# A change to a kernel

A Trainium2 kernel in raw Bass. Each change is traced through the code before it is run; then its result is given, and at the end why.

## The inputs

From the reference program:

~~~python
kernel_name = 'mk_decoder_preln_d2_seqx_r8_1fea44'
~~~

The reference program's inputs, by name, type and shape:

~~~text
x: float32 [4, 256, 256]
ctx_1024: float32 [4, 256, 128]
L0_attn_Wq: float32 [256, 256]
L0_attn_Wk: float32 [64, 256]
L0_attn_Wv: float32 [64, 256]
L0_attn_Wo: float32 [256, 256]
L0_xattn_in_proj_w: float32 [256, 128]
L0_xattn_conv_w: float32 [256, 1, 4]
L0_xattn_conv_b: float32 [256]
L0_xattn_x_proj_w: float32 [40, 256]
L0_xattn_dt_proj_w: float32 [256, 8]
L0_xattn_dt_proj_b: float32 [256]
L0_xattn_A_log: float32 [256, 16]
L0_xattn_D: float32 [256]
L0_ffn_gate_w: float32 [704, 256]
L0_ffn_up_w: float32 [704, 256]
L0_ffn_down_w: float32 [256, 704]
L0_ffn_gate_s: float32 [704]
L0_ffn_up_s: float32 [704]
L0_ffn_down_s: float32 [256]
L1_attn_w_qkv: float32 [3072, 256]
L1_attn_w_o: float32 [256, 2048]
L1_attn_qn_g: float32 [128]
L1_attn_qn_b: float32 [128]
L1_attn_kn_g: float32 [128]
L1_attn_kn_b: float32 [128]
L1_xattn_in_proj_w: float32 [256, 128]
L1_xattn_conv_w: float32 [256, 4]
L1_xattn_conv_b: float32 [256]
L1_xattn_x_proj_w: float32 [40, 256]
L1_xattn_dt_proj_w: float32 [256, 8]
L1_xattn_dt_proj_b: float32 [256]
L1_xattn_A_log: float32 [256, 16]
L1_xattn_D: float32 [256]
L1_ffn_Wr: float32 [32, 256]
L1_ffn_br: float32 [32]
L1_ffn_W1: float32 [32, 128, 256]
L1_ffn_W2: float32 [32, 256, 128]
L1_ffn_Ws1: float32 [256, 256]
L1_ffn_Ws2: float32 [256, 256]
~~~

## The kernel

This version passes the check below. Parts that the changes do not touch are left out, as marked.

~~~python
from contextlib import ExitStack
import concourse.bass as bass
import numpy as np
from concourse import mybir
F32 = mybir.dt.float32
BF16 = mybir.dt.bfloat16
F32R = mybir.dt.float32r
I32 = mybir.dt.int32
ALU = mybir.AluOpType
ACT = mybir.ActivationFunctionType
AX = mybir.AxisListType
P = 128
B, S, HID = 4, 256, 256
T = B * S
NT = T // P
HC = HID // P
DM, DI, DS, DC, DR = 128, 256, 16, 4, 8
DT = DI // P
H0, KV0, D0, WIN0 = 8, 2, 32, 64
REP0 = H0 // KV0
NQK0 = (H0 + KV0) * D0
NQKV0 = NQK0 + KV0 * D0
SCORE0 = 256.0 / (D0 ** 0.5) / 30.0
SOFTCAP = 30.0
W0 = P + WIN0
INTER = 704
NI = (INTER + P - 1) // P
H1, KV1, D1 = 16, 4, 128
REP1 = H1 // KV1
NQ1, NK1 = H1 * D1, KV1 * D1
E, G, KG, K, M, SH = 32, 8, 4, 6, 128, 256
EPG = E // G
ROUTE_SCALE = 2.5
SB_LOADS = 2
WRING = 4
PK_IN = 0
PK_CW = PK_IN + DI
PK_CB = PK_CW + DC * DI
PK_DB = PK_CB + DT
# ... lines 40 to 46 stand in the diff
def mlen(i):
    return min(P, INTER - i * P)
class Chain:
    def __init__(self, eng, sem):
        self.eng, self.sem, self.n = eng, sem, 0
    def step(self, ins):
        self.n += 1
        ins.then_inc(self.sem, 1)
        return self.n
    def wait(self, mark=None):
        self.eng.wait_ge(self.sem, self.n if mark is None else mark)
    def link(self, ins):
        self.step(ins)
        self.wait()
def build(nc, io, out):
    ctx = ExitStack()
    with ctx:
        def sb(name, shape, dt=F32):
            return ctx.enter_context(nc.sbuf_tensor(name, shape, dt))
        def sem(name):
            return ctx.enter_context(nc.semaphore(name))
        X = sb("X", [P, NT, HID])
        H = sb("H", [P, NT, HID])
        hT = sb("hT", [P, HC, T])
        ctxp = sb("ctxp", [P, B, S + DC - 1])
        pkb = sb("pkb", [P, PK_N])
        pk = [pkb, pkb]
        skip = sb("skip", [P, 2, DT])
        dtw = [sb(f"dtw{l}", [DR, DI]) for l in range(2)]
        LW = [pk[l][:, PK_CW:PK_CW + DC * DI].rearrange("p (k n) -> p k n", k=DC) for l in range(2)]
        scan_base = nc.sbuf_base
        DEL = sb("DEL", [P, DT, T])
        DU = sb("DU", [P, DT, T])
        ACC = sb("ACC", [P, DT, T])
        U = ACC
        dA = [sb(f"dA{s}", [P, DT, T]) for s in range(2)]
        hS = [sb(f"hS{s}", [P, DT, T]) for s in range(2)]
        BCb = [sb(f"BCb{s}", [P, 2, T]) for s in range(SB_LOADS)]
        def split(name, place, shape):
            return nc.alloc_sbuf_tensor_at(name, shape, F32R, offset=scan_base + place * DT * T * 4)
        hTh, hTl = split("hTh", 0, [P, HC, T]), split("hTl", 1, [P, HC, T])
        MHh, MHl = split("MHh", 2, [P, 2, T]), split("MHl", 3, [P, 2, T])
        Wh, Wl = split("Wh", 4, [P, WRING, 512]), split("Wl", 5, [P, WRING, 512])
        negA = sb("negA", [P, DT * DS])
        cbh = sb("cbh", [P, DT])
        ident = sb("ident", [P, P])
        identb = sb("identb", [P, P], BF16)
        mask0 = sb("mask0", [P, W0 + P], BF16)
        mask1 = sb("mask1", [P, 3 * P], BF16)
        tabs = sb("tabs", [P, 6, 2, D1])
        lnst = sb("lnst", [P, NT, 6])
        lnmv = sb("lnmv", [P, NT, 2])
        lnve = sb("lnve", [P, NT])
        lnrs = sb("lnrs", [P, NT])
        mhalf = sb("mhalf", [P, NT])
        WA = sb("WA", [P, H1 * HID])
        WGU = WA[:, 0:HC * 2 * INTER].rearrange("p (c n) -> p c n", c=HC)
        WO1 = WA[:, 0:H1 * HID].rearrange("p (h n) -> p h n", h=H1)
        fsc = sb("fsc", [P, 3, NI])
        dsc = sb("dsc", [P, HID])
        WB = sb("WB", [P, HC, NQ1 + 2 * NK1])
        WQKV0 = WB[:, 0, 0:HC * NQKV0].rearrange("p (c n) -> p c n", c=HC)
        WO0 = WB[:, 0, HC * NQKV0:HC * NQKV0 + HC * HID].rearrange("p (c n) -> p c n", c=HC)
        WE = [WB[:, 0, 512 * s:512 * s + 512] for s in range(WRING)]
        WS = [WB[:, 1, 512 * s:512 * s + 512] for s in range(2)]
        WRT = WB[:, 1, 1024:1024 + HC * E].rearrange("p (c e) -> p c e", c=HC)
        BR = WB[0:E, 1, 1024 + HC * E:1024 + HC * E + 1]
        wmean = sb("wmean", [P, HC, H1 + KV1])
        arena = sb("arena", [P, 48 * 256])
        kb = 256
        def ar(k0, n):
            return arena[:, int(k0 * kb):int(k0 * kb) + n]
        Q0 = ar(0, NT * NQKV0).rearrange("p (t n) -> p t n", t=NT)
        RA = ar(12, NT * NQK0).rearrange("p (t n) -> p t n", t=NT)
        RB = ar(22, NT * NQK0).rearrange("p (t n) -> p t n", t=NT)
        SQ0 = ar(12, NT * NQKV0)
# ... lines 123 to 182 left out
        bc_dram = nc.dram_tensor("bc_dram", [2, DS, 2, T], F32, kind="Internal").ap()
# ... lines 184 to 189 left out
        names = """act_chain dve_chain pool_chain init lw_ready conv_mm conv_tanh u_ready xdbl_mm xdbl_copied bc_stored
            dtpre_mm sp_abs sp_exp sp_ln delta_ready du_ready acc_ready da_cols_zero da_ready dbu_ready scan_done c_dve c_pool ssm_acc
            ln_mv ln_rstd ln_h ln_tr_mm ln_tr_act ln_tr_dve qkv0_mm qkv0_copied rope0_cos rope0_sin rope0_add rope0_mean rope0_rot rope0_sq rope0_rs rope0_done v0_ready k4_ready tr0_mm tr0_copied
            s0_mm s0_tanh s0_exp pv0_mm pv0_copied pv0_tr at0_den at0_ready a_tr_mm a_tr_act a_tr_dve o0_mm x_new fsc_ready gate_tanh gate_y gate_mm nega_exp nega_ready pt0_fill
            f_mm f_tanh f_hid fd_mm wdn_ready w1_mean w1_centered tabs_ready job_mm job_sq job_rot job_sum job_rstd job_add job_rope
# ... lines 195 to 208 left out
        def _(sp):
# ... lines 210 to 221 left out
            def load_bc(g):
                sp.wait_ge(s["bc_stored"], 16 * (g // DS + 1))
# ... lines 224 to 227 left out
                src = bc_dram[g // DS, g % DS].rearrange("r t -> (r t)").partition_broadcast(P)
# ... lines 229 to 240 left out
            for g in range(SB_LOADS, DS):
# ... lines 242 to 247 left out
            for g in range(DS, 2 * DS):
                load_bc(g)
            sp.wait_ge(s["job_mm"], len(JOB))
# ... lines 251 to 256 left out
                sp.dma_start(WE[e], io["we"][e]).then_inc(ld_we[e], 16)
            sp.wait_ge(s["gate_stored"], 16)
            for e in range(WRING):
                sp.dma_start(GB[e], gate_dram[e].partition_broadcast(P)).then_inc(ld_gb[e], 16)
            with sp.Fori(1, E // WRING, 1) as i:
                for k in range(WRING):
                    sp.wait_ge(s["m_lo"], WRING * i + (k - WRING + 3))
                    sp.dma_start(WE[k], io["we"][bass.ds(WRING * i + k, 1)].rearrange("a p n -> (a p) n")).then_inc(ld_we[k], 16)
                    sp.dma_start(GB[k], gate_dram[bass.ds(WRING * i + k, 1)].rearrange("a t -> (a t)").partition_broadcast(P)).then_inc(ld_gb[k], 16)
            for hf in range(2):
                sp.wait_ge(s["x_new"], XN_GATE1 + 1 + hf)
                sp.dma_start(outr[:, 4 * hf:4 * hf + 4, :], X[:, 4 * hf:4 * hf + 4, :]).then_inc(s["out_done"], 16)
            sp.wait_ge(s["out_done"], 32)
        @block.gpsimd
        def _(pool):
            gp = nc.gpsimd
            ch = Chain(pool, s["pool_chain"])
            gp.memset(mhalf[:], -0.5).then_inc(s["init"], 1)
            floor = float(np.exp(np.float32(-SOFTCAP)))
            gp.memset(PT0[0][:, :, 0, W0:S], floor).then_inc(s["pt0_fill"], 1)
            gp.memset(PT0[0][:, :, 1, 0:P], floor).then_inc(s["pt0_fill"], 1)
            pool.wait_ge(s["init"], 1)
            def ln_rstd(L):
                for hf in range(2):
                    z = slice(4 * hf, 4 * hf + 4)
                    pool.wait_ge(s["ln_mv"], NT * L + 4 * hf + 4)
                    ch.link(gp.tensor_scalar(lnve[:, z], lnmv[:, z, 1], 1e-5, None, ALU.add))
                    gp.tensor_tensor(lnrs[:, z], lnve[:, z], mhalf[:, z], ALU.pow).then_inc(s["ln_rstd"], 1)
            def zero_cols(l, slot):
                if slot == 0:
                    pool.wait_ge(s["bc_stored"], 16 * (l + 1))
                    pool.wait_ge(s["dtpre_mm"], DT * (l + 1))
                else:
                    pool.wait_ge(s["delta_ready"], l + 1)
                gp.memset(dA[slot][:].rearrange("p d (b s) -> p (d b) s", b=B)[:, :, 0:1], 0.0).then_inc(s["da_cols_zero"], 1)
            def ssm_step(l, n):
                g = DS * l + n
                h = hS[g % 2]
                cb = BCb[g % SB_LOADS][:, 1, :]
                if n in C_ON_DVE[l]:
                    pool.wait_ge(s["c_dve"], c_step(g)[1])
                else:
                    pool.wait_ge(s["scan_done"], g + 1)
                    pool.wait_ge(ld_bc[g % SB_LOADS], 16 * (g // SB_LOADS + 1))
                    gp.tensor_tensor(h[:], h[:], cb.unsqueeze(1).broadcast_to([P, DT, T]), ALU.mult).then_inc(s["c_pool"], 1)
                    pool.wait_ge(s["c_pool"], c_step(g)[1])
                if n == 0:
                    pool.wait_ge(s["acc_ready"], l + 1)
                if g:
                    pool.wait_ge(s["ssm_acc"], g)
                gp.tensor_tensor(ACC[:], ACC[:], h[:], ALU.add).then_inc(s["ssm_acc"], 1)
            ln_rstd(0)
            zero_cols(0, 0)
            pool.wait_ge(s["qkv0_copied"], NT)
            pool.wait_ge(ld["rope0"], 32)
            for hf in range(2):
                for x in range(2):
                    pick = lambda a, y: tb0(a)[:, :, hf, :].rearrange("p b (n d) -> p b n d", d=D0)[:, :, :, 16 * y:16 * y + 16]
                    sn = sin0[:, hf, :].rearrange("p (n d) -> p n d", d=D0)[:, :, 16 * x:16 * x + 16]
                    gp.tensor_tensor(pick(RB, x), pick(QK0, 1 - x), sn.unsqueeze(1).broadcast_to([P, B, H0 + KV0, 16]),
                                     ALU.mult).then_inc(s["rope0_sin"], 1)
                    if hf == 0 and x == 1:
                        zero_cols(0, 1)
            pool.wait_ge(s["rope0_sin"], 4)
            pool.wait_ge(s["rope0_cos"], 1)
            gp.tensor_tensor(QK0, RA, RB, ALU.add).then_inc(s["rope0_add"], 1)
            ssm_step(0, 0)
            pool.wait_ge(s["rope0_mean"], 1)
            gp.tensor_tensor(QKV0, QKV0, heads0(st0[:, 0, :]), ALU.subtract).then_inc(s["rope0_rot"], 1)
            ssm_step(0, 1)
            pool.wait_ge(s["rope0_rs"], 1)
            gp.tensor_tensor(QKV0, QKV0, heads0(st0[:, 2, :]), ALU.mult).then_inc(s["rope0_done"], 1)
            pool.wait_ge(s["rope0_done"], 1)
            gp.memset(PT0[1][:, :, 0, W0:S], floor).then_inc(s["pt0_fill"], 1)
            gp.memset(PT0[1][:, :, 1, 0:P], floor).then_inc(s["pt0_fill"], 1)
# ... lines 332 to 344 stand in the diff
                gp.tensor_tensor(w, w, wmean[:, c, :].unsqueeze(2).broadcast_to([P, H1 + KV1, D1]), ALU.add).then_inc(s["w1_centered"], 1)
            zero_cols(1, 0)
            zero_cols(1, 1)
            step = iter(range(DS))
# ... lines 349 to 355 stand in the diff
                ch.link(gp.tensor_scalar(st[:, 1, :], st[:, 0, :], 1.0 / D1, 1e-5, ALU.mult, ALU.add))
                gp.tensor_tensor(st[:, 2, :], st[:, 1, :], mhalf[:], ALU.pow).then_inc(s["job_rstd"], 1)
                pool.wait_ge(s["job_rot"], 3 * (j + 1))
                gp.tensor_tensor(job_a(j), job_a(j), job_b(j), ALU.add).then_inc(s["job_add"], 1)
            left = DS - SSM1_IN_FFN
# ... lines 361 to 366 stand in the diff
            ln_rstd(5)
            def w_low(x, src):
                slot = x % WRING
                gp.tensor_tensor(Wl[:, slot, :], src, Wh[:, slot, :].bitcast(F32), ALU.subtract).then_inc(s["w_lo"], 1)
            def hid_low(p):
                gp.tensor_tensor(MHl[:, p, :], MH[p], MHh[:, p, :].bitcast(F32), ALU.subtract).then_inc(s["m_lo"], 1)
            for x in range(2):
                pool.wait_ge(s["w_hi"], x + 1)
                w_low(x, WS[x])
            pool.wait_ge(s["h_hi"], 2)
            z = slice(512, 1024)
            gp.tensor_tensor(hTl[:, :, z], hT[:, :, z], hTh[:, :, z].bitcast(F32), ALU.subtract).then_inc(s["h_lo_pool"], 1)
            for x in range(2, 4):
                pool.wait_ge(s["w_hi"], x + 1)
                w_low(x, WE[x - 2])
            for x in range(2):
                pool.wait_ge(s["m_hi"], x + 1)
                hid_low(x)
            with pool.Fori(0, E // WRING - 1, 1) as i:
                for k in range(WRING):
                    pool.wait_ge(s["w_hi"], WRING * i + (k + 5))
                    w_low(k, WE[(k + 2) % WRING])
                    pool.wait_ge(s["m_hi"], WRING * i + (k + 3))
                    hid_low(k % 2)
            for e in range(E - WRING, E):
                if e + 2 < E:
                    pool.wait_ge(s["w_hi"], e + 5)
                    w_low(e, WE[(e + 2) % WRING])
                pool.wait_ge(s["m_hi"], e + 3)
                hid_low(e % 2)
        @block.scalar
        def _(act):
            sc = nc.scalar
            ch = Chain(act, s["act_chain"])
            def conv_tanh(l, d):
                act.wait_ge(s["conv_mm"], DT * l + d + 1)
                act.wait_ge(s["lw_ready"], l + 1)
                c0 = CONV_BANK[l] + 2 * d
                if l:
                    act.wait_ge(s["da_ready"], 2 * DS)
                sc.activation(DEL[:, d, :], ps[:, c0:c0 + 2, :].rearrange("p a b -> p (a b)"), ACT.Tanh,
                              bias=cbh[:, d:d + 1], scale=0.5).then_inc(s["conv_tanh"], 1)
            def xdbl_copy(l):
                act.wait_ge(s["xdbl_mm"], l + 1)
                c0 = CONV_BANK[l]
                sc.copy(dA[0][0:DR + 2 * DS, 0, :], ps[0:DR + 2 * DS, c0:c0 + 2, :].rearrange("p a b -> p (a b)")).then_inc(s["xdbl_copied"], 1)
                act.wait_ge(s["xdbl_copied"], l + 1)
                act.dma_start(bc_dram[l].rearrange("n r t -> (n r) t"), dA[0][DR:DR + 2 * DS, 0, :]).then_inc(s["bc_stored"], 16)
            def softplus(l):
                for d in range(DT):
                    act.wait_ge(s["dtpre_mm"], DT * l + d + 1)
                    c0 = CONV_BANK[l] + 2 * d
                    sc.activation(hS[0][:, d, :], ps[:, c0:c0 + 2, :].rearrange("p a b -> p (a b)"), ACT.Abs,
                                  bias=pk[l][:, PK_DB + d:PK_DB + d + 1]).then_inc(s["sp_abs"], 1)
                act.wait_ge(s["sp_abs"], DT * (l + 1))
                sc.activation(hS[0][:], hS[0][:], ACT.Exp, scale=-1.0).then_inc(s["sp_exp"], 1)
            def softplus_ln(l):
                act.wait_ge(s["sp_exp"], l + 1)
                sc.activation(dA[1][:], hS[0][:], ACT.Ln, bias=1.0).then_inc(s["sp_ln"], 1)
            def neg_a(l):
                act.wait_ge(ld[f"pk{l}"], 48 - 16 * l)
                if l:
                    act.wait_ge(s["da_ready"], 2 * DS)
                sc.activation(negA[:], pk[l][:, PK_A:PK_A + DT * DS], ACT.Exp).then_inc(s["nega_exp"], 1)
                act.wait_ge(s["nega_exp"], l + 1)
                sc.mul(negA[:], negA[:], -1.0).then_inc(s["nega_ready"], 1)
            def ssm_step(l, n):
                g = DS * l + n
                if n == 0:
                    act.wait_ge(s["delta_ready"], l + 1)
                    act.wait_ge(s["nega_ready"], l + 1)
                if n < 2:
                    act.wait_ge(s["da_cols_zero"], 2 * l + n + 1)
                if n >= 2:
                    act.wait_ge(s["scan_done"], g - 1)
                for d in range(DT):
                    o = bands(dA[g % 2][:, d, :])[:, :, 1:S]
                    sc.activation(o, bands(DEL[:, d, :])[:, :, 1:S], ACT.Exp,
                                  scale=negA[:, d * DS + n:d * DS + n + 1]).then_inc(s["da_ready"], 1)
# ... lines 446 to 459 left out
            step = iter(range(DS))
            def steps_to(n):
                for k in step:
                    ssm_step(0, k)
# ... lines 464 to 510 left out
            steps_to(DS - 1)
# ... lines 512 to 522 left out
            step = iter(range(DS))
            for j in range(2 * NI):
# ... lines 525 to 537 left out
                if j in FFN_SSM_AT:
                    ssm_step(1, next(step))
            for n in step:
                if n < SSM1_IN_FFN:
                    ssm_step(1, n)
# ... lines 543 to 549 left out
            def job_copy(b, i, x):
                j = JOB[b, i]
# ... lines 552 to 583 left out
            for kind, a in ATT1_PLAN:
# ... lines 585 to 591 left out
                elif kind == "sq":
                    job_sq(JOB[a])
# ... lines 594 to 601 left out
                elif kind == "da":
                    ssm_step(1, a)
# ... lines 604 to 657 left out
        def _(dve):
            v = nc.vector
            ch = Chain(dve, s["dve_chain"])
            def lw(l):
# ... lines 662 to 664 left out
                ch.step(v.tensor_scalar(cbh[:], pk[l][:, PK_CB:PK_CB + DT], 0.5, None, ALU.mult))
# ... lines 666 to 668 left out
            def u_half(l, d):
                dve.wait_ge(s["conv_tanh"], DT * l + d + 1)
                c0 = CONV_BANK[l] + 2 * d
                return ch.step(v.tensor_scalar(DU[:, d, :], ps[:, c0:c0 + 2, :].rearrange("p a b -> p (a b)"),
# ... lines 673 to 676 left out
            def delta_max(l):
                for d in range(DT):
                    dve.wait_ge(s["sp_abs"], DT * l + d + 1)
                    c0 = CONV_BANK[l] + 2 * d
                    ch.step(v.tensor_scalar(DEL[:, d, :], ps[:, c0:c0 + 2, :].rearrange("p a b -> p (a b)"),
                                            pk[l][:, PK_DB + d:PK_DB + d + 1], 0.0, ALU.add, ALU.max))
            def delta_round(l):
# ... lines 684 to 687 left out
                ch.step(v.tensor_tensor(DEL[:], DEL[:], hS[1][:], ALU.subtract))
# ... lines 689 to 700 left out
            def ssm_dbu(l, n):
                g = DS * l + n
# ... lines 703 to 709 left out
            def ssm_scan(l, n):
                g = DS * l + n
# ... lines 712 to 716 left out
                if n in C_ON_DVE[l]:
                    dve.wait_ge(s["scan_done"], g + 1)
                    v.tensor_tensor(h[:], h[:], bcb[:, 1:2, :].broadcast_to([P, DT, T]), ALU.mult).then_inc(s["c_dve"], 1)
            def ssm_step(l, n):
                ssm_dbu(l, n)
                ssm_scan(l, n)
            def ln_stats(L, hf):
                tiles = range(4 * hf, 4 * hf + 4)
                for t in tiles:
# ... lines 726 to 731 left out
                    ch.step(v.bn_stats(lnst[:, t, :], X[:, t, :]))
# ... lines 733 to 736 left out
            def ln_apply(L, hf):
                dve.wait_ge(s["ln_rstd"], 2 * L + hf + 1)
# ... lines 739 to 772 left out
            ssm_step(0, 1)
# ... lines 774 to 800 left out
            for n in range(2, DS):
                ssm_step(0, n)
                for u in range(B * KV0):
                    if AT0_AT[u] == n:
                        at0(u)
                        if u == A_TR_UNIT:
                            a_tr_copy(0)
            a_tr_copy(1)
            lw(1)
            for hf in both:
                residual(0, "o0_mm", hf + 1, hf)
                ln_stats(1, hf)
            def gate(l):
                dve.wait_ge(s["ssm_acc"], DS * (l + 1))
                for hf in both:
                    ln_apply(1 + 3 * l, hf)
                for hf in both:
                    dve.wait_ge(s["gate_tanh"], 2 * l + hf + 1)
                    flat = H[:, 4 * hf:4 * hf + 4, :].rearrange("p a b -> p (a b)")
                    ch.link(v.scalar_tensor_tensor(flat, hT[:, hf, :], 1.0, flat, ALU.add, ALU.mult))
                    for d in range(DT):
                        gt = H[:, 4 * hf:4 * hf + 4, :].rearrange("p (b h) n -> p b h n", h=2)[:, :, d, :]
                        a = bands(ACC[:, d, :])[:, 2 * hf:2 * hf + 2, :]
                        v.scalar_tensor_tensor(a, a, 0.5, gt, ALU.mult, ALU.mult).then_inc(s["gate_y"], 1)
                for hf in both:
                    residual(0, "gate_mm", 2 * l + hf + 1, hf)
                    ln_stats(2 + 3 * l, hf)
            gate(0)
            marks = [u_half(1, d) for d in range(DT)]
            for hf in both:
                ln_apply(2, hf)
            for hf in both:
                ln_tr_copy(1, hf)
            for d in range(DT):
                u_calc(1, d, marks[d])
            dve.wait_ge(ld["ffn"], 48)
            ch.link(v.tensor_scalar(fsc[:, 2, :], fsc[:, 0, :], 0.5, None, ALU.mult))
            v.tensor_tensor(fsc[:, 1, :], fsc[:, 1, :], fsc[:, 2, :], ALU.mult).then_inc(s["fsc_ready"], 1)
            def w1_means():
                dve.wait_ge(ld["wqkv1"], 16)
                for c in range(HC):
                    ch.step(v.tensor_reduce(wmean[:, c, :], WB[:, c, 0:NQ1 + NK1].rearrange("p (h d) -> p h d", d=D1), AX.X, ALU.add))
                ch.wait()
                v.tensor_scalar(wmean[:], wmean[:], -1.0 / D1, None, ALU.mult).then_inc(s["w1_mean"], 1)
            def tables():
                dve.wait_ge(ld["rope1"], 32)
                for x in range(2):
                    row = lambda i: gains[:, 4 * x + i, :].unsqueeze(1).broadcast_to([P, 2, D1])
                    cs, sn = rope1[:, 2 * x, :, :], rope1[:, 2 * x + 1, :, :]
                    t = lambda i: tabs[:, 3 * x + i, :, :]
                    ch.step(v.tensor_tensor(t(0), cs, row(0), ALU.mult))
                    ch.step(v.tensor_tensor(t(1), sn, row(2), ALU.mult))
                    ch.step(v.tensor_tensor(t(2), cs, row(1), ALU.mult))
                    ch.link(v.tensor_tensor(sn, sn, row(3), ALU.mult))
                    last = v.tensor_tensor(t(2), t(2), sn, ALU.add)
                    ch.step(last)
                ch.wait()
            step = iter(range(DS))
            for j in range(2 * NI):
                m, i, hf = mlen(j // 2), j // 2, j % 2
                dve.wait_ge(s["fsc_ready"], 1)
                dve.wait_ge(s["f_tanh"], j + 1)
                v.scalar_tensor_tensor(ft1[j % 2][0:m, :], fth[j % 2][0:m, :], 1.0, ps[0:m, 2 * (j % 2), :], ALU.add,
                                       ALU.mult).then_inc(s["f_hid"], 1)
                dve.wait_ge(s["f_hid"], 2 * j + 1)
                v.scalar_tensor_tensor(hid0[0:m, i, 512 * hf:512 * hf + 512], ps[0:m, 2 * (j % 2) + 1, :], fsc[0:m, 1, i:i + 1],
                                       ft1[j % 2][0:m, :], ALU.mult, ALU.mult).then_inc(s["f_hid"], 1)
                if j == 1:
                    w1_means()
                if j == PREP_DT:
                    delta_max(1)
                if j == PREP_DT + 1:
                    delta_round(1)
                if j == PREP_DT + 2:
                    delta_sum(1)
# ... lines 876 to 890 stand in the diff
            ln_stats(3, 1)
            ln_apply(3, 1)
            def job(b, i):
                j, x = JOB[b, i], 0 if i else 1
                k = job_bank(j)
                pj = ps[:, k:k + 2, :].rearrange("p t (h d) -> p t h d", d=D1)
                bc = lambda a: a.unsqueeze(2).broadcast_to([P, 2, REP1, a.shape[-1]])
# ... lines 898 to 904 stand in the diff
                    v.tensor_tensor(h4(job_b(j))[:, :, :, hd * y:hd * y + hd], pj[:, :, :, hd * (1 - y):hd * (1 - y) + hd],
                                    bc(tabs[:, 3 * x + 1, :, hd * y:hd * y + hd]), ALU.mult).then_inc(s["job_rot"], 1)
            def job_sum(b, i):
                j = JOB[b, i]
                if j >= 2:
                    dve.wait_ge(s["job_rope"], 8 * (j - 1))
                dve.wait_ge(s["job_sq"], j + 1)
                v.tensor_reduce(jst[:, j % 2, 0, :], job_s(j).rearrange("p t (h d) -> p (t h) d", d=D1), AX.X, ALU.add).then_inc(s["job_sum"], 1)
            def job_rope(b, i):
                j, x = JOB[b, i], 0 if i else 1
                dve.wait_ge(s["job_add"], j + 1)
                dve.wait_ge(s["job_rstd"], j + 1)
                if j:
                    dve.wait_ge(s["job_tr_mm"], 2 * j)
                for t in range(2):
                    for h in range(REP1):
                        c = slice(D1 * h, D1 * h + D1)
                        v.scalar_tensor_tensor(R[:, t, c], job_a(j)[:, t, c], jst[:, j % 2, 2, REP1 * t + h:REP1 * t + h + 1],
                                               tabs[:, 3 * x + 2, t, :], ALU.mult, ALU.add).then_inc(s["job_rope"], 1)
            def max1(u):
                p = u % 2
                dve.wait_ge(s["s1_mm"], u + 1)
                if u >= 2:
                    dve.wait_ge(s["s1_exp"], 2 * (u - 1))
                ch.step(v.tensor_reduce(nm1[:, p, 0:1], ps[:, 3 + p, 0:P], AX.X, ALU.max, negate=True))
                v.tensor_reduce(nm1[:, p, 1:2], ps[:, 3 + p, P:3 * P], AX.X, ALU.max, negate=True).then_inc(s["s1_max"], 1)
            def norm1(u):
                p = u % 2
                dve.wait_ge(s["s1_exp"], 2 * (u + 1))
                ch.link(v.reciprocal(rc1[:, p, :], sum1[:, p, :]))
                v.tensor_scalar(P1[p][:, 0:P], P1[p][:, 0:P], rc1[:, p, 0:1], None, ALU.mult).then_inc(s["s1_norm"], 1)
                v.tensor_scalar(P1[p][:, P:3 * P], P1[p][:, P:3 * P], rc1[:, p, 1:2], None, ALU.mult).then_inc(s["s1_norm"], 1)
            for kind, a in ATT1_PLAN:
                if kind == "rot":
                    job(*a)
                elif kind == "ln1":
                    ln_tr_copy(2, 1)
                elif kind == "sum":
                    job_sum(*a)
                elif kind == "rope":
                    job_rope(*a)
                elif kind == "max":
                    max1(a)
                elif kind == "norm":
                    norm1(a)
                elif kind == "dbu":
                    ssm_dbu(1, a)
                elif kind == "scan":
                    ssm_scan(1, a)
                elif kind == "res":
                    dve.wait_ge(s["o1_mm"], H1 * (a + 1))
                    x = X[:, 2 * a:2 * a + 2, :].rearrange("p t d -> p (t d)")
                    v.tensor_tensor(x, x, ps[:, 7, :], ALU.add).then_inc(s["x_new"], 1)
            for hf in both:
                ln_stats(4, hf)
            gate(1)
            for hf in both:
                ln_apply(5, hf)
            for hf in both:
                ln_tr_copy(3, hf)
            z = slice(0, 512)
            dve.wait_ge(s["h_hi"], 1)
            v.tensor_tensor(hTl[:, :, z], hT[:, :, z], hTh[:, :, z].bitcast(F32), ALU.subtract).then_inc(s["h_lo_dve"], 1)
            for z in (rGW, rMS, rT8, rE8):
                ch.step(v.memset(z, -1.0))
            dve.wait_ge(s["r_tr"], 1)
            v.tensor_scalar(rS, ps[:, 6, 0:NT * E].rearrange("p (t e) -> p t e", t=NT), 1.0, None, ALU.add).then_inc(s["r_sum"], 1)
            dve.wait_ge(s["r_sum"], 1)
            ch.link(v.reciprocal(rS, rS))
            q4 = rS.rearrange("p t (g e) -> p (t g) e", e=EPG)
            col = lambda i: q4[:, :, i]
            ch.step(v.tensor_tensor(rg[0], col(0), col(1), ALU.max))
            ch.step(v.tensor_tensor(rg[1], col(0), col(1), ALU.min))
            ch.step(v.tensor_tensor(rg[2], col(2), col(3), ALU.max))
            ch.link(v.tensor_tensor(rg[3], col(2), col(3), ALU.min))
            ch.step(v.tensor_tensor(rg[4], rg[0], rg[2], ALU.max))
            ch.step(v.tensor_tensor(rg[5], rg[0], rg[2], ALU.min))
# ... lines 982 to 985 left out
            for t in range(NT):
                ch.step(v.max(rM8[:, t, :], rGW[:, t, 0:G]))
            ch.wait()
            ch.link(v.tensor_copy(rT8[:, :, 0:KG], rM8[:, :, 0:KG]))
            for t in range(NT):
                ch.step(v.match_replace(rGM[:, t, :], rT8[:, t, :], rGW[:, t, :], -2.0))
# ... lines 992 to 996 left out
            for t in range(NT):
                ch.step(v.max(rM8[:, t, :], rMS[:, t, 0:E]))
            ch.wait()
            ch.link(v.tensor_copy(rE8[:, :, 0:K], rM8[:, :, 0:K]))
            for t in range(NT):
                ch.step(v.match_replace(rME[:, t, :], rE8[:, t, :], rMS[:, t, :], -2.0))
# ... lines 1003 to 1023 left out
        def _(pe):
# ... lines 1025 to 1034 left out
            def xdbl(l):
                pe.wait_ge(s["u_ready"], DT * (l + 1))
                xp = pk[l][:, PK_X:PK_N].rearrange("p (d n) -> p d n", d=DT)
                for hf in range(2):
                    for d in range(DT):
                        last = mm(ps[0:DR + 2 * DS, CONV_BANK[l] + hf, :], xp[:, d, :], U[:, d, 512 * hf:512 * hf + 512],
# ... lines 1041 to 1049 left out
            def ln_tr(i, halves=(0, 1)):
                L = TR_LNS[i]
# ... lines 1052 to 1206 left out
            def rope_job(b, i):
                j = JOB[b, i]
                if any(k <= j for k in V_AFTER[1:]):
                    pe.wait_ge(s["v_copied"], sum(k <= j for k in V_AFTER))
                if j == 1:
                    pe.wait_ge(s["x_new"], XN_FFN)
                if j > 1:
                    pe.wait_ge(s["job_rot"], 3 * j)
                    pe.wait_ge(s["job_sq"], j)
                project(b, NQ1 if i == 0 else NK1 * (i - 1), job_bank(j)).then_inc(s["job_mm"], 1)
            def job_tr(b, i, x):
                j = JOB[b, i]
                pe.wait_ge(s["job_rope"], 8 * (j + 1))
# ... lines 1220 to 1227 left out
            def s1(u):
                b, h = u // H1, u % H1
                g, p = h // REP1, u % 2
                pe.wait_ge(s["job_tr_copied"], 2 * max(JOB[b, 0], JOB[b, 1 + g]) + 2)
# ... lines 1232 to 1268 left out
            for kind, a in ATT1_PLAN:
# ... lines 1270 to 1273 left out
                elif kind == "proj":
                    rope_job(*a)
                elif kind == "tr":
                    job_tr(*a)
                elif kind == "s":
                    s1(a)
                elif kind == "pt":
                    pt1(a)
                elif kind == "pv":
                    pv1(a)
                elif kind == "o":
                    o1(a)
            gate_tr(1)
            ln_tr(3)
            pe.wait_ge(ld["route"], 32)
            for hf in range(2):
                ln_ready(3, hf)
                for c in range(HC):
                    last = mm(ps[0:E, 4 + hf, :], WRT[:, c, :], hT[:, c, 512 * hf:512 * hf + 512], start=(c == 0), stop=(c == HC - 1))
            last.then_inc(s["r_mm"], 1)
            def in_parts(out, wh, wl, xh, xl, start, stop, **kw):
                mm(out, wh, xh, start=start, stop=False, **kw)
                mm(out, wh, xl, start=False, stop=False, **kw)
                return mm(out, wl, xh, start=False, stop=stop, **kw)
            def w1(p, slot):
                for hf in range(2):
                    z = slice(512 * hf, 512 * hf + 512)
                    for c in range(HC):
                        m = slice(M * c, M * c + M)
                        last = in_parts(ps[:, 2 * p + hf, :], Wh[:, slot, m], Wl[:, slot, m], hTh[:, c, z], hTl[:, c, z],
                                        start=(c == 0), stop=(c == HC - 1))
                last.then_inc(s["m_mm"], 1)
            def w2(p, slot, first=False, final=False):
                w = slice(HC * M, HC * M + HID)
                for t in range(NT):
                    z = slice(P * t, P * t + P)
                    last = in_parts(ps[:, 4 + t // 2, 256 * (t % 2):256 * (t % 2) + 256], MHh[:, p, z], MHl[:, p, z],
                                    Wh[:, slot, w], Wl[:, slot, w], start=(first and t % 2 == 0), stop=final, skip_group_check=True)
                last.then_inc(s["m_out"], 1)
            pe.wait_ge(s["h_lo_dve"], 1)
            pe.wait_ge(s["h_lo_pool"], 1)
            pe.wait_ge(s["w_lo"], 1)
            w1(0, 0)
            pe.wait_ge(s["r_exp"], 1)
            for t in range(NT):
                last = tr(ps[:, 6, E * t:E * t + E], rET[:, P * t:P * t + P], ident[0:E, 0:E])
            last.then_inc(s["r_tr"], 1)
            pe.wait_ge(s["w_lo"], 2)
            w1(1, 1)
            pe.wait_ge(s["m_lo"], 1)
            pe.wait_ge(s["r_sum"], 1)
            w2(0, 0, first=True)
            pe.wait_ge(s["w_lo"], 3)
            w1(0, 2)
            pe.wait_ge(s["m_lo"], 2)
            w2(1, 1)
            pe.wait_ge(s["r_gate"], 1)
            for t in range(NT):
                last = tr(ps[0:E, 2 + t // 4, P * (t % 4):P * (t % 4) + P], rGate[:, t, :], ident[:])
            last.then_inc(s["gt_mm"], 1)
            pe.wait_ge(s["gt_copied"], 1)
            pe.wait_ge(s["w_lo"], 4)
            w1(1, 3)
            with pe.Fori(0, E // WRING - 1, 1) as i:
                for k in range(WRING):
                    pe.wait_ge(s["w_lo"], WRING * i + (k + 5))
                    pe.wait_ge(s["m_gated"], WRING * i + (k + 1))
                    w1(k % 2, k)
                    pe.wait_ge(s["m_lo"], WRING * i + (k + 3))
                    w2(k % 2, (k + 2) % WRING)
            for e in range(E - WRING, E):
                if e + 2 < E:
                    pe.wait_ge(s["w_lo"], e + 5)
                    pe.wait_ge(s["m_gated"], e + 1)
                    w1(e % 2, e % WRING)
                pe.wait_ge(s["m_lo"], e + 3)
# ... lines 1350 to 1357 stand in the diff
    parts = {}
    def at(slot, *p):
        parts.setdefault(slot, []).append(p)
    def rope_job(slot, b, i):
        at(slot, "proj", (b, i))
        at(slot, "sq", (b, i))
        at(slot + 1, "rot", (b, i))
        at(slot + 1, "sum", (b, i))
        at(slot + 3, "rope", (b, i))
        for x in range(2):
            at(slot + 4, "tr", (b, i, x))
            at(slot + 4, "trc", (b, i, x))
    def v_job(slot, b):
        at(slot, "v", b)
# ... lines 1372 to 1384 stand in the diff
            v_job(H1 * b + 2 * REP1, b + 1)
    cost = {"rot": 2.4, "sum": 1.2, "rope": 1.7, "dbu": 2.2, "scan": 2.2}
    ssm = []
    for n in range(SSM1_IN_FFN, DS):
        ssm += [("da", n), ("dbu", n), ("scan", n)]
    price = lambda p: cost.get(p[0], 0) * (2 if p[0] == "scan" and p[1] in C_ON_DVE[1] else 1)
    total = sum(price(p) for u in range(units) for p in parts.get(u, [])) + sum(price(p) for p in ssm)
    plan = []
    spent = 0.0
    ok = lambda q: 0 <= q < units
    for u in range(min(parts), units + 4):
        mine = parts.get(u, [])
        pick = lambda *kinds: [p for kind in kinds for p in mine if p[0] == kind]
        tr, trc = pick("tr"), pick("trc")
        if ok(u - 4) and (u - 4) % H1 == H1 - 1:
            plan.append(("res", (u - 4) // H1))
        if ok(u + 1) or u == -1:
            plan.append(("s", u + 1))
        plan += tr[:1] + trc[:1]
        if ok(u):
            plan += [("max", u), ("exp", u)]
        if ok(u - 1):
            plan.append(("norm", u - 1))
        if ok(u - 2):
            plan += [("pv", u - 2), ("at", u - 2)]
        if ok(u - 3):
            plan.append(("o", u - 3))
        plan += tr[1:] + trc[1:]
        plan += pick("ln1", "v", "vc", "proj")
        if ok(u - 1):
            plan += [("pt", u - 1), ("ptc", u - 1)]
        plan += pick("sq", "wo1", "rope", "rot", "sum")
        if ok(u):
            spent += sum(price(p) for p in mine)
            while ssm and spent + price(ssm[0]) / 2 < total * (u + 1) / (0.9 * units):
                spent += price(ssm[0])
                plan.append(ssm.pop(0))
    return plan + ssm
ATT1_PLAN = att1_plan()
JOB = {a: j for j, a in enumerate(a for kind, a in ATT1_PLAN if kind == "proj")}
V_AFTER = [sum(kind == "proj" for kind, a in ATT1_PLAN[:ATT1_PLAN.index(("v", b))]) for b in range(B)]
_ORDER = ["x", "ctxp", "pk0", "pk1", "dtw0", "dtw1", "ident", "identb", "mask0", "mask1", "cos0", "sin0", "rope1", "gains",
          "wqkv0", "wo0", "ffn", "wdn", "skip", "fsc", "dsc", "wqkv1", "wo1", "we", "wrt", "br"]
def _layout(i):
    bf16 = mybir.dt.np(BF16)
    f = np.float32
    a = {k: np.asarray(v) for k, v in i.items()}
    o = {"x": a["x"]}
    c = np.zeros((P, B, S + DC - 1), f)
    c[:, :, DC - 1:] = a["ctx_1024"].transpose(2, 0, 1)
    o["ctxp"] = c
    chan = lambda z: z.reshape(DT, P, -1).transpose(1, 0, 2).reshape(P, -1)
    rows = lambda z: np.broadcast_to(z.reshape(1, -1), (P, z.size))
    for l in range(2):
        q = lambda n: a[f"L{l}_xattn_{n}"]
        cw = q("conv_w").reshape(DI, DC)
        xp = q("x_proj_w")
        order = list(range(DR)) + [DR + DS * r + n for n in range(DS) for r in range(2)]
        o[f"pk{l}"] = np.concatenate([q("in_proj_w").T, rows(cw.T), chan(q("conv_b")), chan(q("dt_proj_b")),
                                      chan(q("A_log")), chan(xp[order].T)], 1)
        o[f"dtw{l}"] = q("dt_proj_w").T
    wt = lambda w: w.T.reshape(-1, P, w.shape[0]).transpose(1, 0, 2)
    o["wqkv0"] = wt(np.concatenate([a["L0_attn_Wq"], a["L0_attn_Wk"], a["L0_attn_Wv"]], 0))
    o["wo0"] = wt(a["L0_attn_Wo"])
    gu = wt(np.concatenate([a["L0_ffn_gate_w"], a["L0_ffn_up_w"]], 0)).reshape(P, -1)
    dn = np.zeros((NI * P, HID), f)
    dn[:INTER] = a["L0_ffn_down_w"].T
    o["ffn"], o["wdn"] = gu, dn.reshape(NI, P, HID).transpose(1, 0, 2)
    o["skip"] = np.stack([chan(a[f"L{l}_xattn_D"]) for l in range(2)], 1)
    sc = np.zeros((2, NI * P), f)
    sc[0, :INTER], sc[1, :INTER] = a["L0_ffn_gate_s"], a["L0_ffn_up_s"]
    o["fsc"] = sc.reshape(2, NI, P).transpose(2, 0, 1)
    o["dsc"] = rows(a["L0_ffn_down_s"])
    o["wqkv1"] = wt(a["L1_attn_w_qkv"])
    o["wo1"] = wt(a["L1_attn_w_o"])
# ... lines 1460 to 1497 left out
~~~

## The check

Each version is built for the chip and then run in the instruction-level simulator with its race detector on. The run must end, and the outputs must be finite and agree with the reference within bounds. A version can fail by a data race, a semaphore race, a deadlock, NaN or inf, wrong values, a read of memory that it has not written, or a refusal by the build. The simulator fills memory that was never written with NaN and refuses most reads of bytes that still belong to an earlier tile.

## Change 1, to the kernel above

~~~diff
--- before.py
+++ after.py
@@ -40,7 +40,7 @@
 PK_A = PK_DB + DT
 PK_X = PK_A + DT * DS
 PK_N = PK_X + DT * (DR + 2 * DS)
-C_ON_DVE = {0: [n for n in range(DS) if n not in (4, 8, 12)], 1: [n for n in range(DS) if n % 3 == 1]}
+C_ON_DVE = {0: [n for n in range(DS) if n not in (3, 7, 11)], 1: [n for n in range(DS) if n % 3 == 1]}
 def c_step(g):
     mine = lambda q: q % DS in C_ON_DVE[q // DS]
     return ("c_dve" if mine(g) else "c_pool"), sum(mine(q) == mine(g) for q in range(g + 1))
@@ -332,13 +332,13 @@
             gp.memset(V0[:, :, D0:D0 + 1], 1.0).then_inc(s["pt0_fill"], 1)
             for n in range(2, DS):
                 ssm_step(0, n)
+            ln_rstd(1)
+            ln_rstd(2)
             pool.wait_ge(ld["wdn"], 16)
             pool.wait_ge(ld["ffn"], 48)
             for i in range(NI):
                 m = mlen(i)
                 gp.tensor_tensor(WDN[0:m, i, :], WDN[0:m, i, :], dsc[0:m, :], ALU.mult).then_inc(s["wdn_ready"], 1)
-            ln_rstd(1)
-            ln_rstd(2)
             pool.wait_ge(s["w1_mean"], 1)
             for c in range(HC):
                 w = WB[:, c, 0:NQ1 + NK1].rearrange("p (h d) -> p h d", d=D1)
@@ -349,7 +349,6 @@
             for _ in range(SSM1_IN_FFN - 1):
                 ssm_step(1, next(step))
             ln_rstd(3)
-            ssm_step(1, next(step))
             def job(j):
                 pool.wait_ge(s["job_sum"], j + 1)
                 st = jst[:, j % 2]
@@ -361,6 +360,8 @@
             for kind, a in ATT1_PLAN:
                 if kind == "sum":
                     job(JOB[a])
+                    if JOB[a] == 1:
+                        ssm_step(1, SSM1_IN_FFN - 1)
                 if kind == "scan":
                     ssm_step(1, a)
             ln_rstd(4)
@@ -876,15 +877,13 @@
                 if j == PREP_DT + 3:
                     delta_u(1)
                     d_u(1)
-                if j == 10:
-                    tables()
                 if j in FFN_SSM_AT:
                     ssm_step(1, next(step))
-            for n in step:
-                if n < SSM1_IN_FFN:
-                    ssm_step(1, n)
+            ssm_step(1, 0)
+            tables()
             residual(4, "fd_mm", 2, 0)
             ln_stats(3, 0)
+            ssm_step(1, 1)
             ln_apply(3, 0)
             ln_tr_copy(2, 0)
             residual(4, "fd_mm", 4, 1)
@@ -898,7 +897,7 @@
                 h4 = lambda a: a.rearrange("p t (h d) -> p t h d", d=D1)
                 dve.wait_ge(s["job_sq"], j + 1)
                 if j > 1:
-                    dve.wait_ge(s["job_rope"], 8 * j)
+                    dve.wait_ge(s["job_rope"], 8 * (j if j > 2 else 1))
                 hd = D1 // 2
                 v.tensor_tensor(h4(job_a(j)), pj, bc(tabs[:, 3 * x, :, :]), ALU.mult).then_inc(s["job_rot"], 1)
                 for y in range(2):
@@ -1350,8 +1349,8 @@
                 w2(e % 2, (e + 2) % WRING, final=(e == E - 1))
 AT0_AT = [7, 8, 10, 11, 12, 14, 15, 15]
 A_TR_UNIT = 4
-SSM1_IN_FFN = 3
-FFN_SSM_AT = [10]
+SSM1_IN_FFN = 2
+FFN_SSM_AT = []
 PREP_XDBL, PREP_DT = 1, 3
 def att1_plan():
     units = B * H1
@@ -1372,13 +1371,14 @@
         at(slot, "vc", b)
     rope_job(-8, 0, 0)
     rope_job(-7, 0, 1)
+    rope_job(-6, 0, 2)
     at(-7, "wo1", 0)
     at(-6, "ln1", 0)
     v_job(-5, 0)
     for b in range(B):
         for g in range(KV1):
             u = H1 * b + REP1 * g
-            if b or g:
+            if b or g > 1:
                 rope_job(u - 6, b, g + 1)
         if b + 1 < B:
             rope_job(H1 * b + REP1, b + 1, 0)
~~~

### Trace

1. The diff, hunk by hunk.
 - `C_ON_DVE[0]`: GpSimd now does the C multiply at layer-0 steps 3, 7, 11 (was 4, 8, 12). Touches `hS`, `BCb`, `c_dve`, `c_pool`.
 - Pool: `ln_rstd(1)` and `ln_rstd(2)` move ahead of the `WDN` scaling. Touches `lnve`, `lnrs`, `ln_rstd`, `wdn_ready`.
 - Pool: the last in-FFN SSM step leaves its place after `ln_rstd(3)` and goes after job 1. Touches `hS`, `ACC`, `ssm_acc`.
 - DVE: `tables()` and SSM steps 0 and 1 run after the FFN loop. Touches `tabs`, `rope1`, `hS`, `scan_done`, `c_dve`.
 - DVE `job`: for j = 2 the wait is `job_rope` 8 instead of 16.
 - `SSM1_IN_FFN` 3 to 2, `FFN_SSM_AT` empty.
 - Plan: `rope_job(-6, 0, 2)` replaces the one at slot -2. Touches `JOB`, `V_AFTER`, job banks, `job_a`, `job_b`, `jst`, `R`.

2. C multiply. Does any count go stale? `c_step(g)` counts steps of the same kind up to g: g=3 gives `c_pool` 1, g=7 gives 2, g=11 gives 3; g=4 is on DVE with count 4. Pool at g=3 waits `scan_done` 4 and `ld_bc[1]` 16*(3//2+1)=32, multiplies `hS[1]`, then waits `c_pool` 1 before the add. DVE tests the same list, so exactly one engine multiplies. Both users printed derive from the list; closed, with the load wait at 224-227 unprinted.

3. `ln_rstd` ahead of `WDN`. Is there a cycle? `ln_rstd(2)` needs `ln_mv` 20 and 24, from `ln_stats(2, hf)` at the end of DVE `gate(0)`. That gate waits `ssm_acc` 16, done by Pool just before, `ln_rstd` 3 and 4 from `ln_rstd(1)`, then `gate_tanh` and `gate_mm`. Nothing printed there needs `wdn_ready`, which serves the later down projection. `lnrs` of L=1 is read by both `ln_apply(1, hf)` before `ln_stats(2, ...)`, so the overwrite follows the reads. `WDN` still follows `ld["wdn"]` 16 and `ld["ffn"]` 48. Closed.

4. SSM steps 0 and 1, layer 1. ACT's FFN loop no longer calls a step; the following `for n in step` gives n = 0, 1. DVE runs (1,0) after its loop; `da_ready` for it comes once ACT ends its own FFN loop, whose tanh work precedes DVE's final `f_hid`. No cycle.
 Pool: `range(SSM1_IN_FFN - 1)` is one trip, step 0, g=16. 0%3 is not 1, so Pool multiplies after `scan_done` 17, then `acc_ready` 2 and `ssm_acc` 16. Then `ln_rstd(3)` waits `ln_mv` 28. DVE has `ln_stats(3,0)` before `ssm_step(1, 1)`, and `ln_apply(3,0)` after it waits `ln_rstd` 7. Step (1,1) uses `hS[1]`, last used by g=15, whose add was done before `gate(0)`; it does not need Pool's later work. `ln_rstd` 8 comes after `ln_stats(3,1)`, which DVE reaches. Closed.

5. Does Pool step 1 land before step 2? `JOB[a] == 1` is met at the second `sum`. Job 1 is (0,1) in slot -7, with its sum in slot -6. SSM entries enter the plan only when `ok(u)`, so u >= 0; the first `scan` is n=2. Pool order is step 0, job 0, job 1, step 1, job 2, ..., step 2. Step 1 waits `c_dve` (1%3=1), already produced by DVE, and `ssm_acc` 17. DVE `dbu` 3 reuses `hS[1]` and comes after. ACT's `da` 2 waits `scan_done` 17, met. All sixteen steps run once each.

6. `tables()` later. It reads `rope1` and writes `tabs`; the printed reader is DVE `job` and `job_rope`, both after it, and it ends with `ch.wait()`. Could another engine overwrite `rope1` in between? Attention work needs the projection of job 0, which needs `ln_apply(3,0)`, after `tables()`. The arena layout is unprinted, but that dependency orders attention writers.

7. Job numbering. Projections by slot: -8 (0,0)=0, -7 (0,1)=1, -6 (0,2)=2, 2 (0,3)=3, 4 (1,0)=4, 6 (0,4)=5. The removed call was at u-6=-2 with g=1, so `if b or g > 1` drops exactly that; (0,2) is still emitted once and has the same number. `V_AFTER[0]` goes from 2 to 3; `V_AFTER[1]` stays 6.

8. Is the j=2 wait reachable? DVE slot -5 has the order rope, rot, sum: `job_rope(0)` then `job(2)`. Wait 8 is met by job 0's eight increments. The old 16 would need job 1's rope, in slot -4, later on the same queue: a deadlock, so the change is needed. `job_sum(2)` waits 8*(2-1)=8, also met. `jst[0]` was last read by `job_rope(0)`, so its reuse is safe.

9. Does wait 8 protect `job_a(2)` and `job_b(2)`? Job 1's values are still live until slot -4. If job 2 shares job 0's buffers, job 0's Pool add precedes its rope, and 8 suffices. Jobs above 2 keep 8*j: job 3 waits 24, all earlier ropes. `job_a` is defined in lines left out; that job 2 does not share job 1's buffer is not shown. Jobs 0 and 1 must differ, since job 1 has no wait.

10. PE and PSUM. Job 2 waits `job_rot` 6 and `job_sq` 2, so all earlier projections have been read, whatever `job_bank` returns. Rot 1 is in DVE slot -6 after `ln1`, and PE also issues `ln1` before that proj; no cycle. Transpose of job 0, slot -4, waits `job_rope` 8 and is not ordered after rot 2. Does that add a new overlap? In steady state job 3's rope precedes job 4's rot in slot 5, and job 3's transpose in slot 6 is likewise unordered with that rot; but `job_bank(2)` and the transpose bank are unprinted, so this remains a possibility only.
 V0 in slot -5 now follows proj 2. If its hidden wait needs nine `job_rot`, DVE rot 2 needs `job_sq` 3 from ACT slot -6, ahead of ACT's `vc`; it is reachable.

11. `R` reuse. Rope 1 (slot -4) waits `job_tr_mm` 2, from job 0's two transposes in slot -4 on PE; rope 2 (slot -3) waits 4, from job 1's in slot -3. Of the ropes, each transpose needs only the preceding one. `s1(4)` needs job 2's copy at count 6, made in slot -2. Pool's job 2 waits `job_sum` 3 and `job_rot` 9, after its step 1. No cycle.

12. Weighing. No printed line shows a fault; semaphore counts and queue orders close. The riskiest access is DVE's write of `job_a(2)` and `job_b(2)` while job 1 is live; `8 * (j if j > 2 else 1)` orders it after job 0's reads, and only the unprinted buffer map could upset it. Next is the earlier job-2 bank next to V0 and the transposes. The forecast is a pass, with those hidden maps as the residual risk.

Verdict before the run: it passes the check (chance of passing: 77 in 100).

### Result

The version passed the check.

## Why change 1 passed

A near version deadlocked:

~~~text
DeadlockException: Deadlock detected!
simulate(): machine quiescent with 24 timeline(s) still parked — deadlock:
  core 0 I-1016: parked on SemWait { wait: SyncWait { sync_type: semaphore, id: 206, ant_name: Some("job_tr_mm"), wait_mode: sem_ge_imm, wait_value: Some(3), wait_reg: None }, receive_overhead_ns: 8 }
  core 0 I-162: parked on SemWait { wait: SyncWait { sync_type: semaphore, id: 146, ant_name: Some("dbu_ready"), wait_mode: sem_ge_imm, wait_value: Some(19), wait_reg: None }, receive_overhead_ns: 0 }
[cut]
~~~

From that version to this one:

~~~diff
--- before.py
+++ after.py
@@ -898,5 +898,5 @@
                 dve.wait_ge(s["job_sq"], j + 1)
                 if j > 1:
-                    dve.wait_ge(s["job_rope"], 8 * j)
+                    dve.wait_ge(s["job_rope"], 8 * (j if j > 2 else 1))
                 hd = D1 // 2
                 v.tensor_tensor(h4(job_a(j)), pj, bc(tabs[:, 3 * x, :, :]), ALU.mult).then_inc(s["job_rot"], 1)
~~~

The change moves job 2, `rope_job(-6, 0, 2)`, ahead of the slot where job 1's rope is issued. In DVE slot -5 the plan order is rope, rot, sum: `job_rope` for job 0, then `job(2)`. Job 1's rope comes in slot -4, later on the same queue. Each rope adds eight to `job_rope`, so only 8 can be reached when `job(2)` waits.

The near version kept `dve.wait_ge(s["job_rope"], 8 * j)`, which asks for 16 at j = 2. DVE then waits for increments that stand behind its own wait. The message fits: one instruction is parked on `job_tr_mm` at 3, which is likely the copy after job 1's first transpose, and that transpose needs `job_rope` 16. Another is parked on `dbu_ready` at 19, the layer-1 step 2 that DVE issues later still. The printed part does not show the parked `job_rope` wait itself; the code supplies that link.

`8 * (j if j > 2 else 1)` asks for 8, which job 0's rope supplies. It also keeps job 2 behind job 0's use of its values. In the kernel before the change, job 2's rot stood at slot -1, after job 1's rope, so 16 was reachable. The deciding rule comes from the code: an in-order queue cannot wait on its own later increment.

The trace in hindsight. The forecast was right. Step 8 decided it: it found that the old value 16 would need job 1's rope, later on the same queue, and that 8 is reachable. The near run agrees. One premise in step 4 is false: `hS[1]` was not last used by g=15, since `delta_round(1)` reads it in DVE's FFN loop, after `gate(0)`. That read stands earlier on the same DVE queue than step (1,1), so step 4's finding of no cycle stands. Steps 9 and 10 rested on left-out lines: the map of `job_a` and `job_b`, `job_bank`, and the transpose banks; step 2 left the `load_bc` wait open and step 6 the arena layout. The pass settles these for the simulator's check only; a run on a chip was not run.

To carry over. When a software-pipelined plan issues a job earlier, recount every wait whose value is computed from the job number, and check that its increments stand before that wait on the queue that issues both.
